# A change to a kernel

A Trainium2 kernel in Tile. Each change is traced through the code before it is run; then its result is given, and at the end why.

## The inputs

From the reference program:

~~~python
kernel_name = 'mk_conv_attn_hybrid_d2_conv_nhwc256_362c03'
~~~

The reference program's inputs, by name, type and shape:

~~~text
x: float32 [1, 64, 64, 256]
L0_conv_W1: float32 [256, 256, 1, 1]
L0_conv_W3: float32 [256, 256, 3, 3]
L0_conv_W5: float32 [256, 256, 5, 5]
L0_conv_Wdw: float32 [768, 1, 3, 3]
L0_conv_Wproj: float32 [256, 256, 1, 1]
L0_conv_temperature: float32 [8, 1, 1]
L1_attn_in_proj_w: float32 [2, 1024, 256]
L1_attn_conv_w: float32 [2, 512, 4]
L1_attn_conv_b: float32 [2, 512]
L1_attn_x_proj_w: float32 [2, 48, 512]
L1_attn_dt_proj_w: float32 [2, 512, 16]
L1_attn_dt_proj_b: float32 [2, 512]
L1_attn_A_log: float32 [2, 512, 16]
L1_attn_Dp: float32 [2, 512]
L1_attn_out_proj_w: float32 [2, 256, 512]
L1_attn_ln_g: float32 [256]
L1_attn_ln_b: float32 [256]
L1_attn_w1: float32 [512, 256]
L1_attn_b1: float32 [512]
L1_attn_w2: float32 [256, 512]
L1_attn_b2: float32 [256]
L1_ffn_Wr: float32 [256, 8]
L1_ffn_br: float32 [8]
L1_ffn_W1: float32 [8, 256, 512]
L1_ffn_b1: float32 [8, 512]
L1_ffn_W2: float32 [8, 512, 256]
L1_ffn_b2: float32 [8, 256]
L1_ffn_gamma: float32 [256]
L1_ffn_beta: float32 [256]
~~~

## The kernel

This version passes the check below. Parts that the changes do not touch are left out, as marked.

~~~python
from contextlib import ExitStack
import concourse.bass as bass
import concourse.tile as tile
from concourse import mybir
from concourse._compat import with_exitstack
from concourse.masks import make_identity
FP = mybir.dt.float32
BF = mybir.dt.bfloat16
I32 = mybir.dt.int32
U32 = mybir.dt.uint32
AF = mybir.ActivationFunctionType
ALU = mybir.AluOpType
AX = mybir.AxisListType
PSUM = bass.MemoryType.PSUM
DRAM = bass.MemoryType.DRAM
P = 128
H = W = 64
NT = H * W
C = 256
CT = C // P
N = 512
NCH = NT // N
NB = NT // P
ROWS = N // W
NE = 8
FF = 512
FT = FF // P
DI = 512
# ... lines 29 to 35 stand in the diff
_FIELDS = [("wdw", 54), ("temp", 2)]
for _d in range(2):
    _FIELDS += [(f"convw{_d}", 16), (f"convb{_d}", 4), (f"dtb{_d}", 4), (f"dp{_d}", 4), (f"alog{_d}", 64)]
_FIELDS += [("lng", 2), ("lnb", 2), ("b1", 4), ("b2", 2), ("wr", 16), ("gamma", 2), ("beta", 2), ("br", 8), ("heads", 8)]
COLS = {}
_at = 0
for _name, _n in _FIELDS:
    COLS[_name] = (_at, _at + _n)
    _at += _n
NCOLS = _at
def step(gen, n=1):
    for _ in range(n):
        if gen is None or next(gen, StopIteration) is StopIteration:
            return False
    return True
def drain(gen):
# ... lines 52 to 59 stand in the diff
        self.gmat = pool.tile([P, P], FP, name="gmat")
        nc.sync.dma_start(out=self.gmat, in_=gmat)
        self.ident = pool.tile([P, P], FP, name="ident")
        make_identity(nc, self.ident)
        self.mean_mat = pool.tile([P, P], FP, name="mean_mat")
# ... lines 65 to 74 stand in the diff
        nc.tensor.matmul(ps, cx.mean_mat, src[:, t, :], start=t == 0, stop=t == CT - 1)
    yield
# ... lines 77 to 83 stand in the diff
    for t in range(CT):
# ... lines 85 to 94 stand in the diff
    RB = 16
    BN = RB * W
    with ExitStack() as ctx:
        one = ctx.enter_context(tc.tile_pool(name="a_one", bufs=1))
        wp = ctx.enter_context(tc.tile_pool(name="a_w", bufs=7))
        padp = ctx.enter_context(tc.tile_pool(name="a_pad", bufs=2))
        accp = ctx.enter_context(tc.tile_pool(name="a_acc", bufs=3))
        sm = ctx.enter_context(tc.tile_pool(name="a_sm", bufs=2))
        pcv = ctx.enter_context(tc.tile_pool(name="a_pcv", bufs=4, space=PSUM))
        pms = ctx.enter_context(tc.tile_pool(name="a_pms", bufs=4, space=PSUM))
        xs = [kS[:, t, :].rearrange("p (h w) -> p h w", w=W) for t in range(CT)]
        for t in range(CT):
            for half in range(2):
                nc.sync.dma_start(
                    out=kS[:, t, 2048 * half : 2048 * half + 2048],
                    in_=xT[P * t : P * t + P, 2048 * half : 2048 * half + 2048],
                )
        def load_w(wk, co, ks):
            tiles = []
            for dy in range(ks):
                w_t = wp.tile([P, CT, ks, P], FP, name="w", tag="w")
                nc.sync.dma_start(out=w_t, in_=wk[co, dy])
                tiles.append(w_t)
            return tiles
# ... lines 119 to 128 left out
        for t in range(CT):
            stats = sm.tile([P, NCH, 6], FP, name="stats", tag="stats")
            for c in range(NCH):
# ... lines 132 to 135 left out
        ps = pms.tile([P, N], FP, name="ps", tag="ps")
        nc.tensor.matmul(ps[:, 0:CT], cx.gmat, mv[:, :, 0], start=True, stop=True)
        nc.vector.tensor_copy(gmean, ps[:, 0:CT])
        dm = one.tile([P, CT], FP, name="dm")
        nc.vector.tensor_tensor(dm, mv[:, :, 0], gmean, ALU.subtract)
        nc.vector.tensor_tensor(dm, dm, dm, ALU.mult)
        nc.vector.tensor_tensor(dm, dm, mv[:, :, 1], ALU.add)
        ps = pms.tile([P, N], FP, name="ps", tag="ps")
        nc.tensor.matmul(ps[:, 0:CT], cx.gmat, dm, start=True, stop=True)
        nc.scalar.activation(grstd, ps[:, 0:CT], AF.Sqrt, bias=cx.eps)
        nc.vector.reciprocal(grstd, grstd)
        for r in range(0, H, 16):
            for t in range(CT):
                nc.vector.tensor_scalar(
                    xpad[:, t, 2 + r : 18 + r, 2 : W + 2], xs[t][:, r : r + 16, :],
                    gmean[:, t : t + 1], grstd[:, t : t + 1], ALU.subtract, ALU.mult,
# ... lines 152 to 159 left out
        def conv_rows(wt, ks, pad, c):
# ... lines 161 to 173 left out
            nc.scalar.copy(pad[:, 1 + ROWS * c : 1 + ROWS * c + ROWS, 1 : W + 1], ps)
        def depthwise(pad, ch, b, acc):
            dst = acc.rearrange("p (h w) -> p h w", w=W)
            for tap in range(9):
                dy, dx = divmod(tap, 3)
                src = pad[:, RB * b + dy : RB * b + dy + RB, dx : dx + W]
                w_ap = cx.col("wdw", 9 * ch + tap)
                if tap == 0:
                    nc.vector.tensor_scalar(dst, src, w_ap, None, ALU.mult)
                else:
                    nc.vector.scalar_tensor_tensor(dst, src, w_ap, dst, ALU.mult, ALU.add)
        def finish_v(acc, t, b):
            for g in range(0, BN // P, 4):
                ps = pms.tile([P, 4, P], FP, name="ps", tag="ps")
                for i in range(4):
                    nc.tensor.transpose(ps[:, i, :], acc[:, P * (g + i) : P * (g + i + 1)], cx.ident)
                kb = b * (BN // P) + g
                nc.scalar.copy(vT[:, kb : kb + 4, P * t : P * t + P], ps)
# ... lines 192 to 195 left out
        def finish_qk(acc, t, b, is_q):
            for j in range(BN // N):
                a = acc[:, N * j : N * j + N]
                sq = sm.tile([P, N], FP, name="sq", tag="sq")
                nc.scalar.activation(sq, a, AF.Square)
                ps = pms.tile([P, N], FP, name="ps", tag="ps")
                nc.tensor.matmul(ps, blk32, sq, start=True, stop=True)
                rn = sm.tile([P, N], FP, name="rn", tag="rn")
                nc.vector.tensor_scalar(rn, ps, 1e-24, None, ALU.max)
                nc.scalar.activation(rn, rn, AF.Sqrt)
                nc.vector.reciprocal(rn, rn)
                if is_q:
                    nc.vector.scalar_tensor_tensor(a, a, temp[:, t : t + 1], rn, ALU.mult, ALU.mult)
                else:
                    nc.vector.tensor_tensor(a, a, rn, ALU.mult)
            nc.sync.dma_start(out=(qd if is_q else kd)[t][:, BN * b : BN * b + BN], in_=acc)
        pending = []
        for kind, wk, ks in (("q", w1, 1), ("k", w3, 3), ("v", w5, 5)):
            for t in range(CT):
# ... lines 215 to 218 left out
                for c in range(NCH):
# ... lines 220 to 223 left out
                    while done < H // RB and (RB * done + RB < ROWS * (c + 1) or c == NCH - 1):
# ... lines 225 to 230 left out
                        if kind == "v":
                            pending.append(lambda acc=acc, t=t, b=b: finish_v(acc, t, b))
                        else:
                            pending.append(lambda acc=acc, t=t, b=b, q=kind == "q": finish_qk(acc, t, b, q))
# ... lines 235 to 237 left out
def attention_phase(cx, xT, wproj, qd, kS, vT, x1d, ud):
    nc, tc = cx.nc, cx.tc
    with ExitStack() as ctx:
        one = ctx.enter_context(tc.tile_pool(name="b_one", bufs=1))
        qp = ctx.enter_context(tc.tile_pool(name="b_q", bufs=2))
        ep = ctx.enter_context(tc.tile_pool(name="b_e", bufs=6))
        sm = ctx.enter_context(tc.tile_pool(name="b_sm", bufs=2))
        op = ctx.enter_context(tc.tile_pool(name="b_o", bufs=2))
        tl = ctx.enter_context(tc.tile_pool(name="b_tl", bufs=1))
# ... lines 247 to 259 left out
        def project(c, oT):
# ... lines 261 to 271 left out
            x1 = tl.tile([P, CT, N], FP, name="x1", tag="x1")
# ... lines 273 to 279 left out
        behind = None
        q_next = load_q(0)
        for c in range(NCH):
# ... lines 283 to 286 left out
            for t in range(CT):
# ... lines 288 to 300 left out
                last = None
                for kb in range(NB):
# ... lines 303 to 316 left out
                    last = (kb, es)
# ... lines 318 to 325 left out
                nc.vector.tensor_tensor(oT[:, t, :], o, rs, ALU.mult)
            drain(behind)
            behind = project(c, oT)
        drain(behind)
def general_attention_phase(cx, xT, wproj, over, qs, qd, kd, vd, md, x1d, ud):
    nc, tc = cx.nc, cx.tc
    with tc.tile_pool(name="g_q", bufs=2) as pool:
        for t in range(CT):
            q_t = pool.tile([P, NT], FP, name="q", tag="q")
            nc.sync.dma_start(out=q_t, in_=qs[t])
            nc.vector.tensor_scalar(q_t, q_t, over[:, t : t + 1], None, ALU.mult)
            nc.sync.dma_start(out=qd[t], in_=q_t)
    with ExitStack() as ctx:
        one = ctx.enter_context(tc.tile_pool(name="g_one", bufs=1))
        kbp = ctx.enter_context(tc.tile_pool(name="g_kb", bufs=1))
        ep = ctx.enter_context(tc.tile_pool(name="g_e", bufs=4))
        sm = ctx.enter_context(tc.tile_pool(name="g_sm", bufs=2))
        tl = ctx.enter_context(tc.tile_pool(name="g_tl", bufs=1))
        psc = ctx.enter_context(tc.tile_pool(name="g_psc", bufs=2, space=PSUM))
        pav = ctx.enter_context(tc.tile_pool(name="g_pav", bufs=2, space=PSUM))
        pmx = ctx.enter_context(tc.tile_pool(name="g_pmx", bufs=1, space=PSUM))
        wpj = one.tile([P, CT, C], FP, name="wpj")
        nc.sync.dma_start(out=wpj, in_=wproj)
        oT = one.tile([P, CT, NT], FP, name="oT")
        vT = one.tile([P, NB, C], FP, name="vT")
# ... lines 351 to 363 left out
        def rows(p, h):
            r = 64 * (p % 2) + 32 * h
            return slice(r, r + 32)
        def load_pair(p):
            i = p % 2
            for h in range(2):
                nc.sync.dma_start(out=kz[i][64 * h : 64 * h + 32, :], in_=kd[p // 2][rows(p, h), :])
# ... lines 371 to 373 left out
        def maxima(p):
# ... lines 375 to 378 left out
            def load_q(c):
                for h in range(2):
                    nc.gpsimd.dma_start(
                        out=qb[c % 3][64 * h : 64 * h + 32, h, :], in_=qd[p // 2][rows(p, h), N * c : N * c + N]
                    )
            load_q(0)
            for b in range(NB):
                if b % 4 == 0 and b // 4 + 1 < NCH:
                    load_q(b // 4 + 1)
                part = sm.tile([P, 2, NCH], FP, name="part", tag="part")
                for kc in range(NCH):
# ... lines 390 to 396 left out
                    if kc == NCH - 1:
                        nc.vector.tensor_reduce(nmx[:, :, b : b + 1], part, AX.X, ALU.max, negate=True)
                    yield
            ps = pmx.tile([P, 2, N], FP, name="mx", tag="mx")
            nc.tensor.transpose(ps[0:64, 0, 0:P], nmx.rearrange("p h b -> p (h b)"), cx.ident)
# ... lines 402 to 404 left out
            yield
        def project(c):
            xr = tl.tile([P, CT, N], FP, name="xr", tag="xr")
            nc.sync.dma_start(out=xr, in_=xT[:, N * c : N * c + N].rearrange("(t p) n -> p t n", p=P))
            yield
            ps = pmx.tile([P, 2, N], FP, name="mx", tag="mx")
            for co in range(CT):
                for t in range(CT):
                    nc.tensor.matmul(
                        ps[:, co, :], wpj[:, t, P * co : P * co + P], oT[:, t, N * c : N * c + N],
                        start=t == 0, stop=t == CT - 1,
                    )
            yield
            x1 = tl.tile([P, CT, N], FP, name="x1", tag="x1")
            nc.vector.tensor_tensor(x1, xr, ps, ALU.add)
            nc.sync.dma_start(out=x1d[c], in_=x1)
            yield
            u = tl.tile([P, CT, N], FP, name="u", tag="u")
            yield from layer_norm(cx, tl, lambda: pmx.tile([P, 2, N], FP, name="mx", tag="mx")[:, 0, :], x1, u)
            nc.sync.dma_start(out=ud[c], in_=u)
            yield
        def load_qx(p, c):
            q_t = qx[c % 3]
            for h in range(2):
                nc.sync.dma_start(
                    out=q_t[64 * h : 64 * h + 32, h, :], in_=qd[p // 2][rows(p, h), N * c : N * c + N]
# ... lines 431 to 435 left out
        drain(maxima(0))
        behind = None
        for p in range(4):
            if p < 3:
                behind = maxima(p + 1)
            kz_p, va_p = kz[p % 2], va[p % 2]
            load_qx(p, 0)
            for c in range(NCH):
                if c + 1 < NCH:
# ... lines 445 to 453 left out
                last = None
                for kb in range(NB):
# ... lines 456 to 459 left out
                        )
                    e = ep.tile([P, 2, N], FP, name="e", tag="e")
                    nc.scalar.activation(e, ps, AF.Exp)
                    if last is not None:
                        weigh(*last)
                    last = (kb, e)
                    step(behind)
                weigh(*last)
                rs = sm.tile([P, N], FP, name="rs", tag="rs")
                for h in range(2):
                    nc.vector.reciprocal(rs[64 * h : 64 * h + 32, :], av[64 * h + 32 : 64 * h + 64, :])
                    nc.vector.tensor_tensor(
                        oT[rows(p, h), p // 2, N * c : N * c + N],
                        av[64 * h : 64 * h + 32, :], rs[64 * h : 64 * h + 32, :], ALU.mult,
                    )
                if p == 3:
# ... lines 476 to 499 stand in the diff
                lst.append(t_)
            a = one.tile([P, ET * DS], FP, name=f"aneg{d}")
            nc.scalar.activation(a, cx.col(f"alog{d}", 0, ET * DS), AF.Exp)
            nc.vector.tensor_scalar(a, a, -1.0, None, ALU.mult)
            aneg.append(a)
# ... lines 505 to 701 stand in the diff
        one = ctx.enter_context(tc.tile_pool(name="d_one", bufs=1))
        io = ctx.enter_context(tc.tile_pool(name="d_io", bufs=3))
        hp = ctx.enter_context(tc.tile_pool(name="d_h", bufs=2))
        tl = ctx.enter_context(tc.tile_pool(name="d_tl", bufs=2))
        pmm = ctx.enter_context(tc.tile_pool(name="d_pmm", bufs=4, space=PSUM))
        po = ctx.enter_context(tc.tile_pool(name="d_po", bufs=2, space=PSUM))
        pln = ctx.enter_context(tc.tile_pool(name="d_pln", bufs=2, space=PSUM))
        mean = one.tile([P, CT], FP, name="mean")
        nc.vector.tensor_reduce(mean, usum, AX.X, ALU.add)
        mrep = one.tile([P, CT, P], FP, name="mrep")
        nc.vector.tensor_scalar(mrep, mean[:, :, None].to_broadcast([P, CT, P]), 1.0 / NT, None, ALU.mult)
        ps = pln.tile([P, N], FP, name="ln", tag="ln")
        for t in range(CT):
            nc.tensor.matmul(
                ps[:, 0:NE], mrep[:, t, :], cx.col("wr", NE * t, NE), start=t == 0, stop=t == CT - 1
            )
        logits = one.tile([P, NE], FP, name="logits")
        nc.vector.tensor_tensor(logits, ps[:, 0:NE], cx.col("br", 0, NE), ALU.add)
        def softmax(x, nm):
            nmax = one.tile([P, 1], FP, name=f"nmax{nm}")
            nc.vector.tensor_reduce(nmax, x, AX.X, ALU.max, negate=True)
            ex = one.tile([P, NE], FP, name=f"ex{nm}")
            nc.scalar.activation(ex, x, AF.Exp, bias=nmax)
            tot = one.tile([P, 1], FP, name=f"tot{nm}")
            nc.vector.tensor_reduce(tot, ex, AX.X, ALU.add)
            nc.vector.reciprocal(tot, tot)
            nc.vector.tensor_scalar(ex, ex, tot, None, ALU.mult)
            return ex
        rw = softmax(logits, 0)
        load = one.tile([P, NE], FP, name="load")
        nc.vector.tensor_scalar(load, rw, float(NT), None, ALU.mult)
# ... lines 733 to 736 left out
        nc.vector.reciprocal(cut, cut)
        nc.vector.tensor_scalar(cut, cut, CAPACITY, None, ALU.mult)
        nc.vector.tensor_tensor(cut, cut, rw, ALU.mult)
# ... lines 740 to 747 left out
        nc.vector.tensor_tensor(den, top[:, 1:2], top[:, 0:1], ALU.subtract)
        nc.scalar.activation(tw[:, 1:2], den, AF.Exp)
        nc.vector.tensor_scalar(den, tw[:, 1:2], 1.0, None, ALU.add)
        nc.vector.reciprocal(den, den)
        nc.vector.tensor_scalar(tw, tw, den, None, ALU.mult)
# ... lines 753 to 758 left out
        nc.vector.tensor_scalar(rowf, rowf, float(P), lanef, ALU.mult, ALU.add)
        w1s, w2s, b1s = [], [], []
        b2s = one.tile([P, CT], FP, name="b2s")
        for k in range(2):
            row = one.tile([P, 1], U32, name=f"row{k}")
            nc.vector.tensor_copy(row, rowf[:, k : k + 1])
            ew = one.tile([P, EXPERT_ROW], FP, name=f"ew{k}")
            nc.gpsimd.indirect_dma_start(
                out=ew, out_offset=None, in_=experts, in_offset=bass.IndirectOffsetOnAxis(ap=row, axis=0)
            )
            a, b, c = 2 * FF, 2 * FF + 4 * C, 2 * FF + 4 * C + FT
            w2k = one.tile([P, FT, C], FP, name=f"w2k{k}")
            nc.vector.tensor_scalar(
                w2k, ew[:, a:b].rearrange("p (f d) -> p f d", f=FT), tw[:, k : k + 1], None, ALU.mult
            )
            if k == 0:
                nc.vector.tensor_scalar(b2s, ew[:, c:], tw[:, 0:1], None, ALU.mult)
            else:
                nc.vector.scalar_tensor_tensor(b2s, ew[:, c:], tw[:, 1:2], b2s, ALU.mult, ALU.add)
            w1s.append(ew[:, 0:a].rearrange("p (t f) -> p t f", t=CT))
            w2s.append(w2k)
            b1s.append(ew[:, b:c])
        def load(c):
            u = io.tile([P, CT, N], FP, name="u", tag="u")
            nc.sync.dma_start(out=u, in_=u2d[c])
            x = io.tile([P, CT, N], FP, name="x", tag="x")
            nc.sync.dma_start(out=x, in_=x2d[c])
            return u, x
        def finish(c, r, x):
            o = io.tile([P, CT, N], FP, name="o", tag="o")
            yield from layer_norm(cx, tl, lambda: pln.tile([P, N], FP, name="ln", tag="ln"), r, o)
            for t in range(CT):
                nc.vector.tensor_scalar(
                    o[:, t, :], o[:, t, :], cx.col("gamma", t), cx.col("beta", t), ALU.mult, ALU.add
                )
            nc.vector.tensor_tensor(o, o, x, ALU.add)
            nc.sync.dma_start(out=outT[:, N * c : N * c + N].rearrange("(t p) n -> p t n", p=P), in_=o)
            yield
        behind = None
        for c in range(NCH):
            u, x = load(c)
            h = hp.tile([P, 2, FT, N], FP, name="h", tag="h")
            for k in range(2):
                for f in range(FT):
                    ps = pmm.tile([P, N], FP, name="mm", tag="mm")
# ... lines 804 to 807 left out
                    nc.scalar.activation(h[:, k, f, :], ps, AF.Gelu, bias=b1s[k][:, f : f + 1])
                    step(behind)
            r = tl.tile([P, CT, N], FP, name="r", tag="r")
            for co in range(CT):
                ps = po.tile([P, N], FP, name="o", tag="o")
                for k in range(2):
                    for f in range(FT):
                        nc.tensor.matmul(
                            ps, w2s[k][:, f, P * co : P * co + P], h[:, k, f, :],
                            start=k + f == 0, stop=k == 1 and f == FT - 1,
                        )
                nc.vector.scalar_tensor_tensor(
                    r[:, co, :], ps, b2s[:, co : co + 1], u[:, co, :], ALU.add, ALU.add
                )
            drain(behind)
            behind = finish(c, r, x)
        drain(behind)
@with_exitstack
def kernel_body(
    ctx: ExitStack, tc: tile.TileContext, xT, small, gmat, w1, w3, w5, wproj,
    w_in, w_x, w_dt, w_out, w_m1, w_m2, experts, outT,
):
# ... lines 830 to 836 stand in the diff
    qd = scratch(CT, [P, NT], "qd")
    kd = scratch(CT, [P, NT], "kd")
    qg = scratch(CT, [P, NT], "qg")
# ... lines 840 to 852 stand in the diff
    over = const.tile([P, CT], FP, name="over")
    nc.vector.tensor_scalar(over, cx.col("temp", 0, CT), -1.0, None, ALU.mult)
    nc.vector.tensor_tensor(over, over, cx.col("temp", 0, CT), ALU.max)
    nc.vector.tensor_scalar(over, over, 1.0 / SAFE, 1.0, ALU.mult, ALU.max)
    hot = const.tile([P, NE], FP, name="hot")
    nc.vector.tensor_scalar(hot, cx.col("heads", 0, NE), -1.0, None, ALU.mult)
    nc.vector.tensor_tensor(hot, hot, cx.col("heads", 0, NE), ALU.max)
    hottest = const.tile([P, 1], FP, name="hottest")
    nc.vector.tensor_reduce(hottest, hot, AX.X, ALU.max)
    beyond = const.tile([P, 1], I32, name="beyond")
    nc.vector.tensor_scalar(beyond, hottest, SAFE, None, ALU.is_gt)
    with tc.tile_pool(name="kv", bufs=1) as kv:
        kS = kv.tile([P, CT, NT], FP, name="kS")
# ... lines 866 to 882 stand in the diff
        k = w.shape[-1]
        return w.reshape(CT, P, CT, P, k, k).transpose(0, 4, 3, 2, 5, 1)
    a = "L1_attn_"
    f = "L1_ffn_"
    fields = {
        "wdw": chan(i["L0_conv_Wdw"].reshape(3 * C, 9)),
        "temp": chan(np.repeat(i["L0_conv_temperature"].reshape(-1), 32)),
        "lng": chan(i[a + "ln_g"]), "lnb": chan(i[a + "ln_b"]), "b1": chan(i[a + "b1"]), "b2": chan(i[a + "b2"]),
        "wr": chan(i[f + "Wr"]), "gamma": chan(i[f + "gamma"]), "beta": chan(i[f + "beta"]),
        "br": np.repeat(i[f + "br"][None, :], P, axis=0),
        "heads": np.repeat(i["L0_conv_temperature"].reshape(1, -1), P, axis=0),
    }
    for d in range(2):
# ... lines 896 to 902 stand in the diff
        [
            i[f + "W1"].reshape(NE, CT, P, FF).transpose(0, 2, 1, 3).reshape(NE * P, CT * FF),
            i[f + "W2"].reshape(NE, FT, P, C).transpose(0, 2, 1, 3).reshape(NE * P, FT * C),
            i[f + "b1"].reshape(NE, FT, P).transpose(0, 2, 1).reshape(NE * P, FT),
            i[f + "b2"].reshape(NE, CT, P).transpose(0, 2, 1).reshape(NE * P, CT),
        ],
        axis=1,
    )
    return {
        "xT": i["x"].reshape(NT, C).T,
        "small": small,
        "gmat": np.kron(np.eye(P // 8), np.ones((8, 8)) / 8).astype(np.float32),
# ... lines 915 to 921 stand in the diff
        "experts": experts,
    }
def kernel(**inputs):
    import numpy as np
    import concourse.bacc as bacc
    from concourse.bass_utils import run_bass_kernel_spmd
    nc = bacc.Bacc("TRN2", target_bir_lowering=False, num_devices=1)
    arrays, args = {}, {}
    for name, value in _layout(inputs).items():
        value = np.ascontiguousarray(value)
        arrays[f"in_{name}"] = value
        args[name] = nc.dram_tensor(f"in_{name}", value.shape, mybir.dt.from_np(value.dtype), kind="ExternalInput").ap()
    args["outT"] = nc.dram_tensor("outT", (C, NT), FP, kind="ExternalOutput").ap()
    with tile.TileContext(nc) as tc:
        kernel_body(tc, **args)
    r = run_bass_kernel_spmd(nc, [arrays], core_ids=[0])
    return np.ascontiguousarray(r.results[0]["outT"].T).reshape(1, H, W, C)
~~~

## The check

Each version is built for the chip and then run in the instruction-level simulator with its race detector on. The run must end, and the outputs must be finite and agree with the reference within bounds. A version can fail by a data race, a semaphore race, a deadlock, NaN or inf, wrong values, a read of memory that it has not written, or a refusal by the build. The simulator fills memory that was never written with NaN and refuses most reads of bytes that still belong to an earlier tile. Tile gives a tile its slot at its first write; tiles of one tag take their slots in the order in which the code first writes them, while other ready work may be reordered; a deadlock over slots is found when the kernel is built.

## Change 1, to the kernel above

~~~diff
--- before.py
+++ after.py
@@ -29,7 +29,7 @@
 ET = DI // P
 DS = 16
 DR = 16
-SG = 2
+SQ = DS // 4
 CAPACITY = 640.0
 SAFE = 40.0
 EXPERT_ROW = 2 * FF + 4 * C + FT + CT
@@ -52,8 +52,9 @@
     while step(gen):
         pass
 class Ctx:
-    def __init__(self, tc, pool, small, gmat):
+    def __init__(self, tc, pool, rows, small, gmat):
         nc = self.nc = tc.nc
+        self.rows = rows
         self.tc = tc
         self.small = pool.tile([P, NCOLS], FP, name="small")
         nc.sync.dma_start(out=self.small, in_=small)
@@ -65,10 +66,14 @@
         nc.vector.memset(self.mean_mat, 1.0 / C)
         self.eps = pool.tile([P, 1], FP, name="eps")
         nc.vector.memset(self.eps, 1e-5)
+        self.sel = pool.tile([P, 32], FP, name="sel")
+        nc.vector.tensor_copy(self.sel, self.ident[:, 0:32])
+        for s in range(1, 4):
+            nc.vector.tensor_tensor(self.sel, self.sel, self.ident[:, 32 * s : 32 * s + 32], ALU.add)
     def col(self, name, i=0, n=1):
         a = COLS[name][0] + i
         return self.small[:, a : a + n]
-def layer_norm(cx, pool, new_psum, src, dst):
+def layer_norm(cx, pool, new_psum, src, dst, mul=None):
     nc = cx.nc
     ps = new_psum()
     for t in range(CT):
@@ -77,7 +82,7 @@
     xc = pool.tile([P, CT, N], FP, name="ln_xc", tag="ln_xc", bufs=1)
     nc.vector.tensor_tensor(xc, src, ps[:, None, :].to_broadcast([P, CT, N]), ALU.subtract)
     yield
-    sq = pool.tile([P, CT, N], FP, name="ln_sq", tag="ln_sq", bufs=1)
+    sq = dst
     nc.scalar.activation(sq, xc, AF.Square)
     yield
     ps = new_psum()
@@ -85,10 +90,20 @@
         nc.tensor.matmul(ps, cx.mean_mat, sq[:, t, :], start=t == 0, stop=t == CT - 1)
     yield
     rstd = pool.tile([P, N], FP, name="ln_rstd", tag="ln_rstd", bufs=1)
-    nc.scalar.activation(rstd, ps, AF.Sqrt, bias=cx.eps)
+    nc.scalar.activation(rstd[0:1, :], ps[0:1, :], AF.Sqrt, bias=cx.eps[0:1, :])
+    row = cx.rows.tile([1, N], FP, name="ln_row", tag="ln_row", bufs=2)
+    nc.sync.dma_start(out=row, in_=rstd[0:1, :])
     yield
-    nc.vector.reciprocal(rstd, rstd)
-    nc.vector.tensor_tensor(dst, xc, rstd[:, None, :].to_broadcast([P, CT, N]), ALU.mult)
+    few = pool.tile([P, N // P], FP, name="ln_few", tag="ln_few", bufs=1)
+    nc.sync.dma_start(out=few, in_=row.rearrange("o (p j) -> (o p) j", p=P))
+    yield
+    nc.vector.reciprocal(few, few)
+    inv = cx.rows.tile([1, N], FP, name="ln_inv", tag="ln_inv", bufs=2)
+    nc.sync.dma_start(out=inv.rearrange("o (p j) -> (o p) j", p=P), in_=few)
+    yield
+    nc.sync.dma_start(out=rstd, in_=inv.to_broadcast([P, N]))
+    yield
+    (mul or nc.vector).tensor_tensor(dst, xc, rstd[:, None, :].to_broadcast([P, CT, N]), ALU.mult)
     yield
 def conv_phase(cx, xT, w1, w3, w5, temp, qd, kd, vd, kS, vT):
     nc, tc = cx.nc, cx.tc
@@ -476,24 +491,25 @@
                     drain(behind)
                     behind = project(c)
             drain(behind)
-def mamba_phase(cx, w_in, w_x, w_dt, w_out, w1, w2, x1d, ud, bcd, x2d, u2d, usum):
+def mamba_phase(cx, w_in, w_x, w_dt, w_out, w1, w2, x1d, ud, bcd, dtd, x2d, u2d, usum):
     nc, tc = cx.nc, cx.tc
     with ExitStack() as ctx:
         one = ctx.enter_context(tc.tile_pool(name="c_one", bufs=1))
         pr = ctx.enter_context(tc.tile_pool(name="c_pr", bufs=2))
-        sp = ctx.enter_context(tc.tile_pool(name="c_sp", bufs=1))
+        sp = ctx.enter_context(tc.tile_pool(name="c_sp", bufs=2))
         bcp = ctx.enter_context(tc.tile_pool(name="c_bc", bufs=2))
-        dap = ctx.enter_context(tc.tile_pool(name="c_da", bufs=3))
-        hp = ctx.enter_context(tc.tile_pool(name="c_h", bufs=2))
+        dtp = ctx.enter_context(tc.tile_pool(name="c_dt", bufs=3))
+        up = ctx.enter_context(tc.tile_pool(name="c_u", bufs=3))
+        hp = ctx.enter_context(tc.tile_pool(name="c_h", bufs=3))
         tl = ctx.enter_context(tc.tile_pool(name="c_tl", bufs=1))
-        py = ctx.enter_context(tc.tile_pool(name="c_py", bufs=1, space=PSUM))
+        pda = ctx.enter_context(tc.tile_pool(name="c_pda", bufs=2, space=PSUM))
+        py = ctx.enter_context(tc.tile_pool(name="c_py", bufs=2, space=PSUM))
         pmm = ctx.enter_context(tc.tile_pool(name="c_pmm", bufs=2, space=PSUM))
-        ptl = ctx.enter_context(tc.tile_pool(name="c_ptl", bufs=2, space=PSUM))
-        win, wx, wdt, wout, aneg, halo, state = [], [], [], [], [], [], []
+        win, wx, wout, aneg, halo, state, taps = [], [], [], [], [], [], []
         for d in range(2):
             for lst, src, shape, nm in (
                 (win, w_in, [P, CT, 2 * DI], "win"), (wx, w_x, [P, ET, DR + 2 * DS], "wx"),
-                (wdt, w_dt, [DR, DI], "wdt"), (wout, w_out, [P, ET, C], "wout"),
+                (wout, w_out, [P, ET, C], "wout"),
             ):
                 t_ = one.tile(shape, FP, name=f"{nm}{d}")
                 nc.sync.dma_start(out=t_, in_=src[d])
@@ -505,197 +521,226 @@
             hl = one.tile([P, ET, 3], FP, name=f"halo{d}")
             nc.vector.memset(hl, 0.0)
             halo.append(hl)
-            st = one.tile([P, ET, DS], FP, name=f"state{d}")
+            st = one.tile([P, DI // 32, SQ], FP, name=f"state{d}")
             nc.vector.memset(st, 0.0)
             state.append(st)
+            tp = one.tile([P, ET * 4, P], FP, name=f"taps{d}")
+            for j in range(ET * 4):
+                nc.vector.tensor_scalar(tp[:, j, :], cx.ident, cx.col(f"convw{d}", j), None, ALU.mult)
+            taps.append(tp)
+        wdt = one.tile([32 + DR, DI], FP, name="wdt")
+        for d in range(2):
+            nc.sync.dma_start(out=wdt[32 * d : 32 * d + DR, :], in_=w_dt[d])
         w1s = one.tile([P, CT, 2 * C], FP, name="w1s")
         nc.sync.dma_start(out=w1s, in_=w1)
         w2s = one.tile([P, FT, C], FP, name="w2s")
         nc.sync.dma_start(out=w2s, in_=w2)
         def mm_psum():
             return pmm.tile([P, N], FP, name="mm", tag="mm")
-        def tail_psum():
-            return ptl.tile([P, N], FP, name="tl", tag="tl")
-        def prepare(i, got):
+        def in_proj(d, u, e):
+            ps = mm_psum()
+            for t in range(CT):
+                nc.tensor.matmul(
+                    ps, win[d][:, t, P * e : P * e + P], u[:, t, ::-1] if d else u[:, t, :],
+                    start=t == 0, stop=t == CT - 1,
+                )
+            return ps
+        def gate(i):
+            yield
+            z = sp.tile([P, ET, N], FP, name="z", tag="z", bufs=1)
+            gots[i]["z"] = z
+            for e in range(ET):
+                nc.scalar.activation(z[:, e, :], in_proj(i % 2, gots[i]["u"], ET + e), AF.Silu)
+                yield
+        def prepare(i):
             c, d = divmod(i, 2)
             u = pr.tile([P, CT, N], FP, name="u", tag="u")
             nc.sync.dma_start(out=u, in_=ud[NCH - 1 - c if d else c])
             yield
-            def in_proj(e):
+            xp = sp.tile([P, ET, N + 3], FP, name="xp", tag="wide", bufs=1)
+            nc.scalar.copy(xp[:, :, 0:3], halo[d])
+            for e in range(ET):
+                nc.scalar.copy(xp[:, e, 3:], in_proj(d, u, e))
+                yield
+            nc.scalar.copy(halo[d], xp[:, :, N : N + 3])
+            xc = pr.tile([P, ET, N], FP, name="xc", tag="xc")
+            gots[i] = {"u": u, "xc": xc}
+            for e in range(ET):
                 ps = mm_psum()
-                for t in range(CT):
+                for k in range(4):
                     nc.tensor.matmul(
-                        ps, win[d][:, t, P * e : P * e + P], u[:, t, ::-1] if d else u[:, t, :],
-                        start=t == 0, stop=t == CT - 1,
+                        ps, taps[d][:, 4 * e + k, :], xp[:, e, k : k + N], start=k == 0, stop=k == 3
                     )
-                return ps
-            xp = sp.tile([P, ET, N + 3], FP, name="xp", tag="xp")
-            nc.vector.tensor_copy(xp[:, :, 0:3], halo[d])
-            for e in range(ET):
-                nc.scalar.copy(xp[:, e, 3:], in_proj(e))
+                nc.scalar.activation(xc[:, e, :], ps, AF.Silu, bias=cx.col(f"convb{d}", e))
                 yield
-            nc.vector.tensor_copy(halo[d], xp[:, :, N : N + 3])
-            xc = pr.tile([P, ET, N], FP, name="xc", tag="xc")
-            for e in range(ET):
-                a = xc[:, e, :]
-                nc.vector.tensor_scalar(
-                    a, xp[:, e, 0:N], cx.col(f"convw{d}", 4 * e), cx.col(f"convb{d}", e), ALU.mult, ALU.add
-                )
-                for k in range(1, 4):
-                    nc.vector.scalar_tensor_tensor(
-                        a, xp[:, e, k : k + N], cx.col(f"convw{d}", 4 * e + k), a, ALU.mult, ALU.add
-                    )
-                yield
-            z = pr.tile([P, ET, N], FP, name="z", tag="z")
-            for e in range(ET):
-                nc.scalar.copy(z[:, e, :], in_proj(ET + e))
-                yield
-            nc.scalar.activation(xc, xc, AF.Silu)
-            nc.scalar.activation(z, z, AF.Silu)
-            yield
             ps = mm_psum()
             nx = DR + 2 * DS
             for e in range(ET):
                 nc.tensor.matmul(ps[0:nx, :], wx[d][:, e, :], xc[:, e, :], start=e == 0, stop=e == ET - 1)
-            xd = pr.tile([nx, N], FP, name="xd", tag="xd")
-            nc.vector.tensor_copy(xd, ps[0:nx, :])
-            nc.sync.dma_start(out=bcd[i], in_=xd[DR:nx, :])
-            yield
-            dt = pr.tile([P, ET, N], FP, name="dt", tag="dt")
+            xd = sp.tile([nx, N], FP, name="xd", tag="xd", bufs=1)
+            nc.scalar.copy(xd, ps[0:nx, :])
+            at = 0 if d else DR
+            nc.sync.dma_start(out=bcd[i], in_=xd[at : at + 2 * DS, :])
+            yield
+            ex = sp.tile([P, ET, N + 3], FP, name="ex", tag="wide", bufs=1)
+            dt = sp.tile([P, ET, N], FP, name="dt", tag="dt", bufs=1)
+            r = slice(32 * d, 32 * d + DR)
             for e in range(ET):
                 ps = mm_psum()
-                nc.tensor.matmul(ps, wdt[d][:, P * e : P * e + P], xd[0:DR, :], start=True, stop=True)
-                bias = cx.col(f"dtb{d}", e)
-                ex = sp.tile([P, N], FP, name="ex", tag="ex", bufs=2)
-                nc.scalar.activation(ex, ps, AF.Abs, bias=bias)
-                nc.vector.tensor_scalar(dt[:, e, :], ps, bias, 0.0, ALU.add, ALU.max)
-                nc.scalar.activation(ex, ex, AF.Exp, scale=-1.0)
-                lg = sp.tile([P, N], FP, name="lg", tag="lg", bufs=2)
-                nc.scalar.activation(lg, ex, AF.Ln, bias=1.0)
-                rd = sp.tile([P, N], FP, name="rd", tag="rd", bufs=2)
-                nc.vector.tensor_scalar(rd, ex, 1.0, -1.0, ALU.add, ALU.add)
-                nc.vector.tensor_tensor(rd, ex, rd, ALU.subtract)
-                nc.vector.tensor_tensor(lg, lg, rd, ALU.add)
-                nc.vector.tensor_tensor(dt[:, e, :], dt[:, e, :], lg, ALU.add)
+                nc.tensor.matmul(ps, wdt[r, P * e : P * e + P], xd[r, :], start=True, stop=True)
+                nc.scalar.activation(ex[:, e, 0:N], ps, AF.Abs, bias=cx.col(f"dtb{d}", e))
+                nc.scalar.activation(dt[:, e, :], ps, AF.Relu, bias=cx.col(f"dtb{d}", e))
                 yield
-            dtx = pr.tile([P, ET, N], FP, name="dtx", tag="dtx")
-            nc.vector.tensor_tensor(dtx, dt, xc, ALU.mult)
-            got.update(xc=xc, z=z, dt=dt, dtx=dtx)
-            yield
-        def scan(i, got, behind):
+            nc.scalar.activation(ex[:, :, 0:N], ex[:, :, 0:N], AF.Exp, scale=-1.0)
+            yield
+            for e in range(ET):
+                lg = sp.tile([P, N], FP, name="lg", tag="lg")
+                nc.scalar.activation(lg, ex[:, e, 0:N], AF.Ln, bias=1.0)
+                rd = sp.tile([P, N], FP, name="rd", tag="rd", bufs=1)
+                nc.gpsimd.tensor_scalar(rd, ex[:, e, 0:N], 1.0, -1.0, ALU.add, ALU.add)
+                nc.gpsimd.tensor_tensor(rd, ex[:, e, 0:N], rd, ALU.subtract)
+                nc.gpsimd.tensor_tensor(rd, rd, lg, ALU.add)
+                nc.gpsimd.tensor_tensor(dt[:, e, :], dt[:, e, :], rd, ALU.add)
+                nc.sync.dma_start(out=dtd[2 * i][P * e : P * e + P, :], in_=dt[:, e, :])
+                dtx = sp.tile([P, N], FP, name="dtx", tag="dtx", bufs=1)
+                nc.gpsimd.tensor_tensor(dtx, dt[:, e, :], xc[:, e, :], ALU.mult)
+                nc.sync.dma_start(out=dtd[2 * i + 1][P * e : P * e + P, :], in_=dtx)
+                yield
+        def load_bc(i):
+            tiles = []
+            for nm, r in (("b", 0), ("c", DS)):
+                t_ = bcp.tile([P, SQ, N], FP, name=nm, tag=nm)
+                rows = bcd[i][r : r + DS, :].rearrange("(k s) n -> s k n", s=4)
+                for s in range(4):
+                    nc.sync.dma_start(
+                        out=t_[32 * s : 32 * s + 32], in_=rows[s : s + 1].to_broadcast([32, SQ, N])
+                    )
+                tiles.append(t_)
+            return tiles
+        def load_dt(i, e, j):
+            tiles = []
+            for v, nm in enumerate(("dtr", "dtxr")):
+                t_ = dtp.tile([P, 2, N], FP, name=nm, tag=nm)
+                r = P * e + 32 * j
+                rows = dtd[2 * i + v][r : r + 64, :].rearrange("(j p) n -> p j n", p=32)
+                for s in range(4):
+                    nc.sync.dma_start(out=t_[32 * s : 32 * s + 32], in_=rows)
+                tiles.append(t_)
+            return tiles
+        def finish(i, e, k, hs, y):
+            for j in range(4):
+                nc.tensor.matmul(
+                    y[32 * j : 32 * j + 32, :], cx.sel, hs[j // 2][:, j % 2, :], start=k == 0, stop=k == SQ - 1
+                )
+            if k < SQ - 1:
+                return
             c, d = divmod(i, 2)
-            dt, dtx = got["dt"], got["dtx"]
-            y = py.tile([P, ET, N], FP, name="y", tag="y")
-            def load_bc(s0):
-                tiles = []
-                for nm, r in (("b", 0), ("c", DS)):
-                    t_ = bcp.tile([P, SG, N], FP, name=nm, tag=nm)
-                    nc.sync.dma_start(
-                        out=t_, in_=bcd[i][r + s0 : r + s0 + SG, :][None, :, :].to_broadcast([P, SG, N])
-                    )
-                    tiles.append(t_)
-                return tiles
-            def emit(e, s0, da):
-                for s in range(SG):
-                    nc.tensor.matmul(
-                        y[:, e, :], cx.ident, da[:, s, :], start=s0 + s == 0, stop=s0 + s == DS - 1
-                    )
-            nxt = load_bc(0)
-            last = None
-            for s0 in range(0, DS, SG):
-                bt, ct = nxt
-                if s0 + SG < DS:
-                    nxt = load_bc(s0 + SG)
-                for e in range(ET):
-                    da = dap.tile([P, SG, N], FP, name="da", tag="da")
-                    for s in range(SG):
-                        k = DS * e + s0 + s
-                        nc.scalar.activation(da[:, s, :], dt[:, e, :], AF.Exp, scale=aneg[d][:, k : k + 1])
-                    h = hp.tile([P, SG, N], FP, name="h", tag="h")
-                    nc.vector.tensor_tensor(h, bt, dtx[:, e, None, :].to_broadcast([P, SG, N]), ALU.mult)
-                    for s in range(SG):
-                        nc.vector.tensor_tensor_scan(
-                            h[:, s, :], da[:, s, :], h[:, s, :], state[d][:, e, s0 + s : s0 + s + 1],
-                            ALU.mult, ALU.add,
-                        )
-                    nc.gpsimd.tensor_copy(state[d][:, e, s0 : s0 + SG], h[:, :, N - 1])
-                    nc.vector.tensor_tensor(da, h, ct, ALU.mult)
-                    if last is not None:
-                        emit(*last)
-                    last = (e, s0, da)
-                    step(behind)
-            emit(*last)
-            g, z = got["xc"], got["z"]
-            for e in range(ET):
-                nc.vector.scalar_tensor_tensor(
-                    g[:, e, :], g[:, e, :], cx.col(f"dp{d}", e), y[:, e, :], ALU.mult, ALU.add
-                )
-            nc.vector.tensor_tensor(g, g, z, ALU.mult)
+            g, z = gots[i]["xc"], gots[i]["z"]
+            nc.vector.scalar_tensor_tensor(g[:, e, :], g[:, e, :], cx.col(f"dp{d}", e), y, ALU.mult, ALU.add)
+            nc.gpsimd.tensor_tensor(g[:, e, :], g[:, e, :], z[:, e, :], ALU.mult)
+            if e < ET - 1:
+                return
+            if d == 0:
+                m_of[c] = tl.tile([P, CT, N], FP, name="m", tag="m")
             for co in range(CT):
                 ps = mm_psum()
-                for e in range(ET):
+                for f in range(ET):
                     nc.tensor.matmul(
-                        ps, wout[d][:, e, P * co : P * co + P], g[:, e, :], start=e == 0, stop=e == ET - 1
+                        ps, wout[d][:, f, P * co : P * co + P], g[:, f, :], start=f == 0, stop=f == ET - 1
                     )
                 if d == 0:
-                    nc.vector.tensor_copy(m_of[c][:, co, :], ps)
+                    nc.scalar.copy(m_of[c][:, co, :], ps)
                 else:
                     nc.vector.tensor_tensor(m_of[c][:, co, :], m_of[c][:, co, :], ps, ALU.add)
+            if d == 1:
+                drain(tails.pop() if tails else None)
+                tails.append(tail(c))
         def tail(c):
             m = m_of[c]
-            x1 = tl.tile([P, CT, N], FP, name="x1", tag="x1")
+            hn = tl.tile([P, CT, N], FP, name="hn", tag="hn")
+            yield from layer_norm(cx, tl, mm_psum, m, hn, nc.gpsimd)
+            for t in range(CT):
+                nc.scalar.activation(
+                    hn[:, t, :], hn[:, t, :], AF.Identity, scale=cx.col("lng", t), bias=cx.col("lnb", t)
+                )
+            x1 = tl.tile([P, CT, N], FP, name="x1", tag="ln_xc")
             nc.sync.dma_start(out=x1, in_=x1d[c])
-            hn = tl.tile([P, CT, N], FP, name="hn", tag="hn")
-            yield from layer_norm(cx, tl, tail_psum, m, hn)
-            for t in range(CT):
-                nc.vector.tensor_scalar(
-                    hn[:, t, :], hn[:, t, :], cx.col("lng", t), cx.col("lnb", t), ALU.mult, ALU.add
-                )
-            yield
-            nc.vector.tensor_tensor(x1, x1, m, ALU.add)
-            a1 = tl.tile([P, FT, N], FP, name="a1", tag="a1")
+            yield
+            nc.gpsimd.tensor_tensor(m, x1, m, ALU.add)
+            a1 = sp.tile([P, FT, N + 3], FP, name="a1", tag="wide", bufs=1)
             for f in range(FT):
-                ps = tail_psum()
+                ps = mm_psum()
                 for t in range(CT):
                     nc.tensor.matmul(ps, w1s[:, t, P * f : P * f + P], hn[:, t, :], start=t == 0, stop=t == CT - 1)
-                nc.scalar.activation(a1[:, f, :], ps, AF.Identity, bias=cx.col("b1", f))
-                nc.vector.scalar_tensor_tensor(a1[:, f, :], a1[:, f, :], 0.01, a1[:, f, :], ALU.mult, ALU.max)
+                nc.scalar.activation(a1[:, f, 0:N], ps, AF.Prelu, bias=cx.col("b1", f), alpha=0.01)
                 yield
-            x2 = x1
+            x2 = m
             for co in range(CT):
-                ps = tail_psum()
+                ps = mm_psum()
                 for f in range(FT):
-                    nc.tensor.matmul(ps, w2s[:, f, P * co : P * co + P], a1[:, f, :], start=f == 0, stop=f == FT - 1)
+                    nc.tensor.matmul(ps, w2s[:, f, P * co : P * co + P], a1[:, f, 0:N], start=f == 0, stop=f == FT - 1)
                 nc.vector.scalar_tensor_tensor(
-                    x2[:, co, :], ps, cx.col("b2", co), x1[:, co, :], ALU.add, ALU.add
+                    x2[:, co, :], ps, cx.col("b2", co), m[:, co, :], ALU.add, ALU.add
                 )
                 yield
             nc.sync.dma_start(out=x2d[c], in_=x2)
             u2 = tl.tile([P, CT, N], FP, name="u2", tag="hn")
-            yield from layer_norm(cx, tl, tail_psum, x2, u2)
+            yield from layer_norm(cx, tl, mm_psum, x2, u2, nc.gpsimd)
             nc.sync.dma_start(out=u2d[c], in_=u2)
             nc.vector.tensor_reduce(usum[:, :, c : c + 1], u2, AX.X, ALU.add)
             yield
         def both(a, b):
-            alive = True
-            while alive:
-                alive = step(a) | step(b)
-                yield
-        m_of = {}
-        got = {}
-        drain(prepare(0, got))
-        rest = None
+            for gen in (a, b):
+                while step(gen):
+                    yield
+        m_of, tails = {}, []
+        gots = {}
+        drain(prepare(0))
+        bc_next = load_bc(0)
+        dts = {(0, 0, j): load_dt(0, 0, j) for j in (0, 2)}
+        last = None
         for i in range(2 * NCH):
-            c, d = divmod(i, 2)
-            if d == 0:
-                m_of[c] = tl.tile([P, CT, N], FP, name="m", tag="m", bufs=2)
-            nxt = {}
-            behind = both(prepare(i + 1, nxt) if i + 1 < 2 * NCH else None, rest)
-            scan(i, got, behind)
-            drain(behind)
-            rest = tail(c) if d else None
-            got = nxt
-        drain(rest)
+            d = i % 2
+            prep = both(gate(i), prepare(i + 1) if i + 1 < 2 * NCH else None)
+            bt, ct = bc_next
+            for e in range(ET):
+                if e == ET - 1 and i + 1 < 2 * NCH:
+                    drain(prep)
+                    bc_next = load_bc(i + 1)
+                nxt = (i, e + 1) if e < ET - 1 else (i + 1, 0)
+                if nxt[0] < 2 * NCH:
+                    dts[nxt + (0,)] = load_dt(*nxt, 0)
+                y = py.tile([P, N], FP, name="y", tag="y")
+                for k in range(SQ):
+                    hs = []
+                    for j in range(0, 4, 2):
+                        dtr, dtxr = dts[i, e, j]
+                        g = 4 * e + j
+                        da = pda.tile([P, 2, N], FP, name="da", tag="da")
+                        for v in range(2):
+                            a = SQ * (g + v) + k
+                            nc.scalar.activation(da[:, v, :], dtr[:, v, :], AF.Exp, scale=aneg[d][:, a : a + 1])
+                        u = up.tile([P, 2, N], FP, name="dbx", tag="dbx")
+                        nc.gpsimd.tensor_tensor(u, dtxr, bt[:, k, None, :].to_broadcast([P, 2, N]), ALU.mult)
+                        for v in range(2):
+                            nc.vector.tensor_tensor_scan(
+                                da[:, v, :], da[:, v, :], u[:, v, :], state[d][:, g + v, k : k + 1],
+                                ALU.mult, ALU.add,
+                            )
+                        nc.vector.tensor_copy(state[d][:, g : g + 2, k], da[:, :, N - 1])
+                        h = hp.tile([P, 2, N], FP, name="h", tag="h")
+                        nc.vector.tensor_tensor(h, da, ct[:, k, None, :].to_broadcast([P, 2, N]), ALU.mult)
+                        hs.append(h)
+                        step(prep)
+                        if tails:
+                            step(tails[0])
+                        if j == 0 and last is not None:
+                            finish(*last)
+                        if k == SQ - 1 and j == 0 and nxt[0] < 2 * NCH:
+                            dts[nxt + (2,)] = load_dt(*nxt, 2)
+                    last = (i, e, k, hs, y)
+        finish(*last)
+        drain(tails.pop())
 def expert_phase(cx, experts, x2d, u2d, usum, outT):
     nc, tc = cx.nc, cx.tc
     with ExitStack() as ctx:
@@ -830,7 +875,7 @@
     const = ctx.enter_context(tc.tile_pool(name="const", bufs=1))
     dram = ctx.enter_context(tc.tile_pool(name="dram", bufs=1, space=DRAM))
     nc = tc.nc
-    cx = Ctx(tc, const, small, gmat)
+    cx = Ctx(tc, const, dram, small, gmat)
     usum = const.tile([P, CT, NCH], FP, name="usum")
     def scratch(n, shape, nm):
         return [dram.tile(shape, FP, name=f"{nm}{i}") for i in range(n)]
@@ -840,13 +885,14 @@
     md = scratch(4, [64, P], "md")
     x1d = scratch(NCH, [P, CT, N], "x1d")
     ud = scratch(NCH, [P, CT, N], "ud")
-    bcd = scratch(2 * NCH, [2 * DS, N], "bcd")
+    bcd, dtd = scratch(2 * NCH, [2 * DS, N], "bcd"), scratch(4 * NCH, [DI, N], "dtd")
     x2d = scratch(NCH, [P, CT, N], "x2d")
     u2d = scratch(NCH, [P, CT, N], "u2d")
     vd = dram.tile([P, NB, C], FP, name="vd")
-    x1g, ug, x2g, u2g, bcg = (
+    x1g, ug, x2g, u2g, bcg, dtg = (
         scratch(NCH, [P, CT, N], "x1g"), scratch(NCH, [P, CT, N], "ug"), scratch(NCH, [P, CT, N], "x2g"),
         scratch(NCH, [P, CT, N], "u2g"), scratch(2 * NCH, [2 * DS, N], "bcg"),
+        scratch(4 * NCH, [DI, N], "dtg"),
     )
     temp = const.tile([P, CT], FP, name="temp")
     nc.vector.tensor_scalar(temp, cx.col("temp", 0, CT), SAFE, -SAFE, ALU.min, ALU.max)
@@ -866,17 +912,19 @@
         vT = kv.tile([P, NB, C], FP, name="vT")
         conv_phase(cx, xT, w1, w3, w5, temp, qd, kd, vd, kS, vT)
         attention_phase(cx, xT, wproj, qd, kS, vT, x1d, ud)
-    mamba_phase(cx, w_in, w_x, w_dt, w_out, w_m1, w_m2, x1d, ud, bcd, x2d, u2d, usum)
+    mamba_phase(cx, w_in, w_x, w_dt, w_out, w_m1, w_m2, x1d, ud, bcd, dtd, x2d, u2d, usum)
     expert_phase(cx, experts, x2d, u2d, usum, outT)
     with tc.If(nc.values_load(beyond[0:1, 0:1]) > 0):
         general_attention_phase(cx, xT, wproj, over, qd, qg, kd, vd, md, x1g, ug)
-        mamba_phase(cx, w_in, w_x, w_dt, w_out, w_m1, w_m2, x1g, ug, bcg, x2g, u2g, usum)
+        mamba_phase(cx, w_in, w_x, w_dt, w_out, w_m1, w_m2, x1g, ug, bcg, dtg, x2g, u2g, usum)
         expert_phase(cx, experts, x2g, u2g, usum, outT)
 def _layout(i):
     import numpy as np
     def chan(a):
         a = a.reshape(-1, P, *a.shape[1:])
         return np.moveaxis(a, 0, 1).reshape(P, -1)
+    def quads(a):
+        return a.reshape(DI // 32, 32, SQ, 4).transpose(3, 1, 0, 2).reshape(P, -1)
     def lhs(w):
         return np.moveaxis(w.T.reshape(-1, P, w.shape[0]), 0, 1)
     def conv_w(w):
@@ -896,7 +944,7 @@
         fields |= {
             f"convw{d}": chan(i[a + "conv_w"][d]), f"convb{d}": chan(i[a + "conv_b"][d]),
             f"dtb{d}": chan(i[a + "dt_proj_b"][d]), f"dp{d}": chan(i[a + "Dp"][d]),
-            f"alog{d}": chan(i[a + "A_log"][d]),
+            f"alog{d}": quads(i[a + "A_log"][d]),
         }
     small = np.concatenate([fields[n] for n, _ in _FIELDS], axis=1)
     experts = np.concatenate(
@@ -915,7 +963,7 @@
         "w1": conv_w(i["L0_conv_W1"]), "w3": conv_w(i["L0_conv_W3"]), "w5": conv_w(i["L0_conv_W5"]),
         "wproj": lhs(i["L0_conv_Wproj"].reshape(C, C)),
         "w_in": np.stack([lhs(w) for w in i[a + "in_proj_w"]]),
-        "w_x": np.stack([lhs(w) for w in i[a + "x_proj_w"]]),
+        "w_x": np.stack([lhs(w) for w in (i[a + "x_proj_w"][0], np.roll(i[a + "x_proj_w"][1], -DR, axis=0))]),
         "w_dt": i[a + "dt_proj_w"].transpose(0, 2, 1),
         "w_out": np.stack([lhs(w) for w in i[a + "out_proj_w"]]),
         "w_m1": lhs(i[a + "w1"]), "w_m2": lhs(i[a + "w2"]),
~~~

### Trace

1. Hunks, in order.
 - `SG` becomes `SQ = 4`.
 - `Ctx` gains `rows` (the DRAM pool) and `sel` [128, 32].
 - `layer_norm` squares into `dst`. The reciprocal now goes through `ln_row`, `few` and `ln_inv`, with more yields.
 - Mamba pools: `c_sp` bufs 2, new `c_dt`, `c_u`, `c_pda`; `c_py` bufs 2; `c_ptl` removed.
 - `state` is [P, 16, 4], `taps` are diagonals, and one `wdt` has rows 0..15 and 32..47.
 - `gate` is new and `prepare` is rewritten. `xp`, `ex` and the tail's `a1` share tag "wide" with bufs=1.
 - `load_bc` is rewritten, and `load_dt` and `finish` are new. `tail` takes its PSUM from `mm_psum`, and `m` has one buffer.
 - `both` runs its generators one after the other.
 - Host side: `quads` for alog, and a roll of x_proj for d=1.

2. PSUM space. `da` is [P, 2, N] fp32 = 4096 B = 2 banks, times 2 = 4. `y` takes 2 and `mm` takes 2. The total is 8 of 8 banks, so it fits, but the tail and `prepare` now share only two `mm` slots.

3. SBUF space, bytes per partition, padded to 32.
 - c_one: 16384 (win) + 1536 + 8192 + 512 + 128 + 512 + 16384 (taps) + 2048 + 4096 + 4096 = 53888.
 - c_pr: 24576.
 - c_sp: z 8192, wide 8256, xd 2048, dt 8192, lg 4096, rd 2048, dtx 2048 = 34880.
 - c_bc 32768, c_dt 24576, c_u 12288, c_h 12288.
 - c_tl: m, hn, ln_xc at 4096 each, rstd 2048, few 32 = 14368.
 - Sum 209632. The visible const tiles are small 1152, three matrices 1536, sel 128, usum 64 and six small ones 192, together 3072.
 - Total 212704, against about 212,800. It fits by about 100 B on the printed tiles.

4. Layout of the scan. Partition 32s+p holds state 4k+s of channel 32g+p. `load_bc` maps row 4k+s to `t_[32s.., k]`. `quads` gives [s, p, g, k] at column 4g+k, and `a = SQ * (g + v) + k` matches. `sel` sums the four blocks into 32 outputs. Values agree.

5. Operands. `wdt[r]` and `xd[r]` both start at partition 0 or 32. For d=1 the roll puts B and C in rows 0..31 and dt in rows 32..47, so `at = 0` is right. Pool instructions read `ex`, `rd`, `lg`, `dt`, `dtxr`, `bt`, `xc`, `z`, `x1`, `m`, `rstd`, all SBUF. The scan reads `da` from PSUM and `u` from SBUF, one PSUM tensor input. The Trainium skill's PSUM page bars GpSimd from PSUM and a second PSUM input on VectorE; neither occurs here.

6. Does the shared tag "wide" hold, given that prep and tail are interleaved? Each `i` has 4·4·2 = 32 slots, and each slot runs `step(prep)`, then `step(tails[0])`, then perhaps `finish`. Prep steps by count:
 - 1: the bare yield of `gate`. 2..5: z e0..e3.
 - 6: gate ends; `prepare` loads u.
 - 7..10: xp e0..e3, with the first write of `xp` (the halo copy) in 7.
 - 11..14: convolution e0..e3, matmuls reading `xp[:, e, k : k + N]`.
 - 15: wx. 16..19: ex and dt. 20: Exp. 21..24: lg and the rest.
 So `xp` is live through step 14, and `ex` from 16 to 24. `drain(prep)` comes before slot 25.

7. Tail by count. `finish` for (1, 3, 3) runs in slot 1 of i=2, after `step(prep)` with `tails` empty, and appends `tail(0)`. Tail step Tn therefore runs in slot n+1. `layer_norm` has nine yields: mean, xc, sq, var, sqrt, few, reciprocal, reload, multiply. T10 is the Identity pass and the x1 load. T11 is `a1` f=0, T12..T14 are f=1..3, T15 and T16 are the matmuls reading `a1`. So `a1` is first written in slot 12, while `xp` still has readers in slots 13 and 14.

8. Is that overlap harmless, since other ready work may be reordered? `a1`'s first write waits for the release of `xp`, and so for convolution e=3. Scalar work of `prepare` could go ahead of it. The remaining question is whether the PSUM tag lets e=3 go ahead. First writes of tag "mm", i=2, in code order:
 - slot 12: A = conv e1, B = a1 f0
 - slot 13: C = conv e2, D = a1 f1
 - slot 14: E = conv e3, F = a1 f2

9. Run with two slots. A is written, then B. A is freed by `nc.scalar.activation(xc[:, e, :], ps, AF.Silu, ...)`, and C takes its place. B is freed only by `nc.scalar.activation(a1[:, f, 0:N], ps, AF.Prelu, ...)`, which needs the "wide" slot. C is freed by its Silu and D takes the slot. D is freed only by the f=1 Prelu into the same `a1`. E comes next and needs B or D freed.

10. The cycle: E waits for an `mm` slot held by B and D; B and D wait for `a1`; `a1` waits for `xp` to be released; that waits for E, which reads `xp[:, 3, ...]`. Reordering cannot break it, since D must be first written before E in tag "mm" and `xp` before `a1` in tag "wide". An engine order is not needed for the argument.

11. Can a line shift the counts? `both` runs `gate` fully before `prepare`, and the sixth call falls through into `prepare` in the same step, as counted. i=2 has `i + 1 < 16`, so `prepare(3)` exists. Only the drain at e=3 jumps ahead, long after slot 14. Nothing shifts them. i=0 and i=1 are clean: no tail exists there.

12. Remaining places. `m` with one buffer: `tail(0)` ends at T27, slot 28 of i=2, before `m` of c=1 is made in slot 1 of i=3; that closes. `dts` holds three buffers per tag: current j=0, current j=2 and the next j=0; the next j=2 is loaded after the last read of the current j=0. `hs` entries are consumed one k later: at j=0 the new h takes the third slot, then `finish` frees the two old ones. `ln_row` and `ln_inv` are DRAM tiles, written and read under tile dependencies.

13. Weighing. Space fits narrowly, layouts agree, and operand rules hold. The slot cycle of steps 8 to 10 is certain on every schedule and arises in the first tail, at i=2, so the scheduling of the build should be unable to give E a slot. The forecast is a deadlock over slots, found when the kernel is built.

Verdict before the run: it deadlocks (chance of passing: 6 in 100).

### Result

The version deadlocked.

~~~text
DeadlockException: Deadlock detected!
Tile a1_13707 (needed by I-13711, InstActivation from kernel.py::675) is waiting for a slot of tag 'wide' of pool 'c_sp' (bufs=1); all of that tag's slots are held by xp_13578.
Tile mm_13746 (needed by I-13747, InstMatmult from kernel.py::571) is waiting for a slot of tag 'mm' (without tag= or offset=, a tile's tag is its name) of pool 'c_pmm' (bufs=2); all of that tag's slots are held by mm_13708, mm_13728.
Tile u_14906 (needed by I-14907, InstDMACopy from kernel.py::558) is waiting for a slot of tag 'u' (without tag= or offset=, a tile's tag is its name) of pool 'c_pr' (bufs=2); all of that tag's slots are held by u_13562, u_14264.
If the tiles on a line above must be live at the same time, raise bufs= for their tag or give some of them another tag.
  line 983, in kernel: with tile.TileContext(nc) as tc:
~~~

## Trying a fix

Steps 8 to 10 found it: `a1_13707` is the tail's tile, `xp_13578` the holder of 'wide', `mm_13708` and `mm_13728` are B and D, and `mm_13746` is E. A third `mm` slot lets E run; `y` can cede its second bank.

~~~diff
--- before.py
+++ after.py
@@ -504,6 +504,6 @@
         tl = ctx.enter_context(tc.tile_pool(name="c_tl", bufs=1))
         pda = ctx.enter_context(tc.tile_pool(name="c_pda", bufs=2, space=PSUM))
-        py = ctx.enter_context(tc.tile_pool(name="c_py", bufs=2, space=PSUM))
-        pmm = ctx.enter_context(tc.tile_pool(name="c_pmm", bufs=2, space=PSUM))
+        py = ctx.enter_context(tc.tile_pool(name="c_py", bufs=1, space=PSUM))
+        pmm = ctx.enter_context(tc.tile_pool(name="c_pmm", bufs=3, space=PSUM))
         win, wx, wout, aneg, halo, state, taps = [], [], [], [], [], [], []
         for d in range(2):
~~~

With B and D held, E takes the third slot and releases `xp`. Later `ex` waits for `a1` while the first two `dt` products hold two slots; the third serves both products that read `a1`. PSUM stays at 4 + 1 + 3 = 8 banks. Each `y` is read in `finish` before the next is written. The risk is a fault in values or in a later phase that the deadlock hid. Chance of passing: 82 in 100.

The patched version stopped with an error in the simulator.

~~~text
NotImplementedError: the simulator doesn't model ACTIVATE function Prelu
~~~

### A second try, on top of the first

The first cause was right: the build no longer deadlocks, and the run now reaches the simulator, where a second fault that the deadlock hid shows. The message says that ACTIVATE function `Prelu` is not modelled. The only printed use is in `tail`: `nc.scalar.activation(a1[:, f, 0:N], ps, AF.Prelu, bias=cx.col("b1", f), alpha=0.01)`. Change 1 put it in place of two instructions: `AF.Identity` with the same bias, then the maximum of 0.01 times the value and the value. That pair gives the same function, since 0.01 is below 1. The repair restores it on `a1[:, f, 0:N]`, in the padded tile of tag "wide"; the rest of the change stays. Every other activation in the printed mamba code is one of `Exp`, `Silu`, `Abs`, `Relu`, `Ln`, `Identity`, `Square` and `Sqrt`.

~~~diff
--- before.py
+++ after.py
@@ -673,5 +673,8 @@
                 for t in range(CT):
                     nc.tensor.matmul(ps, w1s[:, t, P * f : P * f + P], hn[:, t, :], start=t == 0, stop=t == CT - 1)
-                nc.scalar.activation(a1[:, f, 0:N], ps, AF.Prelu, bias=cx.col("b1", f), alpha=0.01)
+                nc.scalar.activation(a1[:, f, 0:N], ps, AF.Identity, bias=cx.col("b1", f))
+                nc.vector.scalar_tensor_tensor(
+                    a1[:, f, 0:N], a1[:, f, 0:N], 0.01, a1[:, f, 0:N], ALU.mult, ALU.max
+                )
                 yield
             x2 = m
~~~

The pair uses functions that the passing kernel already ran. The activation still frees its `mm` slot, and the maximum works in place in SBUF, so no slot, bank or byte is added and the yields keep their counts. `Relu` is new with the change but stands in `prepare`, before the first tail. What remains is a wrong value, a race or another refusal further on, which the stop in the simulator could still hide. Chance of passing: 84 in 100.

The patched version passed the check.

The run confirms that a third `mm` slot breaks the circle and that the restored pair agrees with the reference within bounds; the patched version was not run on a chip. The first patch cures the deadlock and gives up the second `y` buffer. The second meets a limit of the simulator and gives up the single `Prelu` instruction. The pass does not show whether `Prelu` itself would give the right values.

## Why change 1 failed

The deciding rule is the one that the check states: a tile gets its slot at its first write, and tiles of one tag are first written in code order. A circle of holders over two tags therefore survives every reordering of ready work.

The earlier kernel also alternated `prepare` and `tail`, but `xp` and `a1` had separate tags there, and the tail used its own PSUM pool `c_ptl`.

The second fault follows another rule: the simulator runs only the activation functions that it models. The earlier kernel built the same slope from `AF.Identity` and a VectorE maximum, so it never met that limit.

On a chip. The build stops while the instructions are being ordered, so no program exists and nothing reaches a chip.

The trace in hindsight. Steps 8 to 10 decided it, resting on the counts in steps 6 and 7, which recount correctly. The byte total of step 3 recounts to 212704, leaving about 100 under about 212,800, though on visible tiles only. The first result settled the ordering; the pass of the patched version adds that the layouts of step 4 and the operands of step 5 satisfy the check. The trace named no second fault: `AF.Prelu` stands in the diff, but step 5 looked at memories and start partitions, not at activation functions.

To carry over. When interleaved generators are made to share tags whose slots can run out, write out the first writes of those tags in code order and check that the waits for slots and releases do not close a circle; a wait in one direction alone is no deadlock. One more slot in a tag of the circle can open it. Check also that the simulator models each newly used activation function.
